# A change to a kernel

A Trainium2 kernel in Tile. Each change is traced through the code before it is run; then its result is given, and at the end why.

## The inputs

The reference program's inputs, by name, type and shape:

~~~text
L0_attn_x: float32 [2, 1024, 128]
L0_attn_Wq: float32 [128, 128]
L0_attn_Wk: float32 [128, 128]
L0_attn_Wv: float32 [128, 128]
L0_attn_Wo: float32 [128, 128]
L0_attn_Wd: float32 [1, 128]
L0_attn_bd: float32 [1]
L0_attn_out_scale: float32 [1]
L0_ffn_routers: float32 [4, 128, 16]
L0_ffn_W1: float32 [16, 128, 512]
L0_ffn_W2: float32 [16, 512, 128]
L1_attn_W_ctrl: float32 [128, 864]
L1_attn_b_ctrl: float32 [864]
L1_attn_W_block: float32 [64, 2, 2]
L1_attn_qconv_w: float32 [128, 4]
L1_attn_kconv_w: float32 [128, 4]
L1_attn_vconv_w: float32 [128, 4]
L1_attn_rms_m_w: float32 [8]
L1_attn_rms_v_w: float32 [128]
L1_attn_W_out: float32 [256, 128]
L1_attn_b_out: float32 [128]
L1_ffn_router_w: float32 [8, 128]
L1_ffn_router_b: float32 [8]
L1_ffn_expert_w: float32 [8, 128, 128]
L1_ffn_expert_b: float32 [8, 128]
~~~

## The kernel

This version passes the check below. Parts that the changes do not touch are left out, as marked.

~~~python
import math
from contextlib import ExitStack
import concourse.bass as bass
import concourse.tile as tile
from concourse import mybir
from concourse.masks import make_identity
from concourse._compat import with_exitstack
F32 = mybir.dt.float32
F16 = mybir.dt.float16
I32 = mybir.dt.int32
AF = mybir.ActivationFunctionType
ALU = mybir.AluOpType
# ... lines 13 to 15 left out
PE = mybir.EngineType.PE
ACT = mybir.EngineType.Activation
DVE = mybir.EngineType.DVE
POOL = mybir.EngineType.Pool
SP = mybir.EngineType.SP
P = 128
NB = 2
T = 1024
NT = NB * T // P
# ... lines 25 to 31 left out
TABLE = {AF.Sqrt: "sqrt_and_others", AF.Sigmoid: "sigmoid_and_others", AF.Silu: "silu_and_others", AF.Sin: "silu_and_others", AF.Tanh: "silu_and_others", AF.Ln: "natural_log_exp_and_others", AF.Exp: "natural_log_exp_and_others"}
class Net:
# ... lines 34 to 41 left out
    def constants(self):
        nc, cp = self.nc, self.const
        self.ident = cp.tile([P, P], F32, name="ident")
        make_identity(nc, self.ident)
# ... lines 46 to 50 left out
        nc.gpsimd.affine_select(out=tri, in_=ones, pattern=[[1, P]], compare_op=ALU.is_gt,
                                fill=0.0, base=0, channel_multiplier=-1)
# ... lines 53 to 65 left out
        nc.gpsimd.affine_select(out=low, in_=ones, pattern=[[-1, P]], compare_op=ALU.is_gt,
                                fill=0.0, base=0, channel_multiplier=1)
# ... lines 68 to 71 left out
    def ps(self, shape, dt=F32, tag="mm", bufs=2, name=None):
        return self.pps.tile(shape, dt, name=name or tag, tag=tag, bufs=bufs)
    def attn0_load(self):
# ... lines 75 to 80 left out
        nc.sync.dma_start(bd, ins["bd"].unsqueeze(0).to_broadcast([P, 1]))
        osc = w["osc"] = pool.tile([P, 1], F32, name="osc")
        nc.sync.dma_start(osc, ins["out_scale"].unsqueeze(0).to_broadcast([P, 1]))
    def attn0_prepare(self):
        nc, pool, w = self.nc, self.apool, self.aw
        p0 = self.ps([P, P], tag="h", bufs=3)
        nc.tensor.transpose(p0, w["Wo"], self.ident)
# ... lines 88 to 94 left out
        ps = self.ps([P, P], tag="h", bufs=3)
# ... lines 96 to 99 left out
    def attn0_decay(self, ld):
        nc, pool, w = self.nc, self.apool, self.aw
        nc.vector.tensor_scalar(ld, ld, w["bd"], None, ALU.add)
        self.act(ld, ld, AF.Exp, scale=-1.0)
        nc.vector.tensor_scalar(ld, ld, 1.0, None, ALU.add)
        nc.vector.reciprocal(ld, ld)
        self.act(ld, ld, AF.Ln, bias=self.eps8)
        dist = pool.tile([P, T], F32, name="dist", tag="dist")
        nc.gpsimd.iota(dist.bitcast(I32), pattern=[[-1, T]], base=T - P - 1, channel_multiplier=1)
        nc.vector.tensor_scalar(dist, dist.bitcast(I32), 0.0, None, ALU.max)
        self.dist, self.ld = dist, ld
    def decay(self, b):
        nc, pool, dist, ld = self.nc, self.apool, self.dist, self.ld
        wts = []
        for i in range(8):
            wt = pool.tile([P, (i + 1) * P], F32, name=f"wt{i}", tag=f"wt{i}", bufs=2)
            self.act(wt, dist[:, (7 - i) * P:], AF.Exp, scale=ld[:, 8 * b + i:8 * b + i + 1])
            nc.gpsimd.tensor_tensor(wt[:, i * P:(i + 1) * P], wt[:, i * P:(i + 1) * P], self.low, ALU.mult)
            wts.append(wt)
        return wts
    def attn0_inputs(self, xnT):
        nc, pool = self.nc, self.apool
        v2 = self.v2 = pool.tile([P, NT, P], F32, name="v2")
        gT = self.gT = pool.tile([P, NB * T], F32, name="gT")
        for h in range(4):
# ... lines 125 to 128 left out
            nc.scalar.copy(v2[:, 4 * h:4 * h + 4, :], ps)
            ps = self.ps([P, 512], tag="h", bufs=3)
            nc.tensor.matmul(ps, self.aT, xnT[:, 512 * h:512 * (h + 1)], start=True, stop=True)
            nc.scalar.copy(gT[:, 512 * h:512 * (h + 1)], ps)
            yield
    def attn0(self, xnT, put, b, tb):
# ... lines 135 to 138 left out
        def scores(i):
            k = min(4, i + 1 - first)
            ps = self.ps([P, k * P], tag="h", bufs=3)
            s0 = b * T + i * P
            t0 = b * T + first * P
            nc.tensor.matmul(ps, self.gT[:, s0:s0 + P], xnT[:, t0:t0 + k * P], start=True, stop=True)
            pt[i] = pool.tile([P, k * P], F32, name="pt", tag="pt", bufs=2)
            nc.vector.tensor_tensor(pt[i], ps, self.wt[b][i][:, first * P:(first + k) * P], ALU.mult)
        scores(first)
        for i in range(first, 8):
# ... lines 149 to 151 left out
            for j in range(min(4, i + 1 - first)):
                nc.tensor.matmul(op[:, j, :], pt[i][:, j * P:(j + 1) * P], self.v2[:, 8 * b + i, :],
                                 start=(i == first and j == 0), stop=(i == 7),
                                 skip_group_check=True)
        put(b, tb, op)
    def load_experts(self):
# ... lines 158 to 166 left out
        def load(q):
            e = slice(2 * q, 2 * q + 2)
# ... lines 169 to 171 left out
    def route(self, st, G, lg, wout, slot, wprev=None):
# ... lines 173 to 175 left out
        def over_e(a):
            return a.unsqueeze(2).to_broadcast([P, G, E])
        def over_g(a):
            return a.unsqueeze(1).to_broadcast([P, G, E])
# ... lines 180 to 200 left out
        self.act(th, d, AF.Tanh, scale=-0.5)
# ... lines 202 to 205 left out
        for i in range(G):
            k = G - i
            nc.tensor.matmul(pre[:, i + 1:, :], self.ones16,
                             oh[:, i:i + 1, :].to_broadcast([P, k, E]),
# ... lines 210 to 226 left out
    def scatter(self, out, slots, rows, G, bound):
        tc, nc = self.tc, self.nc
        key = out.tensor.name
        for j in range(G):
# ... lines 231 to 233 left out
            if key in self.scattered:
                tc.declare_no_dep(i.ins, group=key, reason="other rows")
            tc.add_to_no_dep_group(key, i.ins)
            self.scattered.add(key)
# ... lines 238 to 243 left out
    def ffn0_slots(self):
# ... lines 245 to 248 left out
        self.slots = [self.dram.tile([NS * P, RW], F32, name=f"rows{l}") for l in range(NL)]
        self.result = self.dram.tile([NT * P, P], F32, name="result")
        self.zero = lambda l: (
            nc.sync.dma_start(self.slots[l].rearrange("(n p) r -> p n r", p=P), z.unsqueeze(1).to_broadcast([P, NS, RW]))
            if l < NL else
            nc.sync.dma_start(self.result.rearrange("(n p) r -> p n r", p=P), z[:, 0:P].unsqueeze(1).to_broadcast([P, NT, P])))
    def ffn0(self, xnT, rows0, normalised, between):
# ... lines 256 to 260 left out
        with tc.manual_schedule(engines={PE, ACT, DVE}):
            next(normalised)
            prepare = self.attn0_prepare()
            next(prepare)
            ld = self.apool.tile([P, NT], F32, name="ld")
            for g in range(4):
# ... lines 267 to 270 left out
                slot = self.small.tile([P, 4], I32, name="slot", tag="slot", bufs=3)
                r = rows0[:, 4 * g:4 * g + 4, :]
                route = self.route(st, 4, lg[:, :, 1:], r[:, :, 128], slot)
                next(route)
                nc.vector.tensor_copy(ld[:, 4 * g:4 * g + 4], lg[:, :, 0])
                next(normalised, None)
                next(prepare, None)
                for _ in route:
                    pass
                self.scatter(self.slots[0], slot, r, 4, NS * P)
                next(inputs)
            self.attn0_decay(ld)
            for _ in between(-1):
                pass
# ... lines 285 to 288 left out
    def ffn0_layer(self, l, fill):
# ... lines 290 to 293 left out
        g, xT, yp, hp, act = {}, {}, {}, {}, {}
        def enter(q):
# ... lines 296 to 301 left out
            xp = self.ps([P, 3 * P], tag="mm", name="xT")
            for j in range(3):
                nc.tensor.transpose(xp[:, j * P:(j + 1) * P], g[q][:, j, 0:P], self.ident)
            xT[q] = pool.tile([P, 3 * P], F32, name="xT", tag="xT", bufs=2)
            nc.vector.tensor_copy(xT[q], xp)
        def up(i):
            q, u = divmod(i, 4)
            e, mp = 2 * q + u // 2, u % 2
            c = slice((u // 2) * CAP, (u // 2 + 1) * CAP)
            hp = self.ps([P, 2, CAP], tag="h", bufs=3)
            for m in range(2):
                w = slice((2 * mp + m) * P, (2 * mp + m + 1) * P)
                nc.tensor.matmul(hp[:, m, :], self.w1[:, e, w], xT[q][:, c], start=True, stop=True)
            act[i] = pool.tile([P, 2, CAP], F32, name="a", tag="a", bufs=3)
            self.act(act[i], hp, AF.Silu)
        def down(i):
            q, u = divmod(i, 4)
            e, mp = 2 * q + u // 2, u % 2
            c = slice((u // 2) * CAP, (u // 2 + 1) * CAP)
# ... lines 321 to 325 left out
        def leave(q):
            gate = g[q][:, :, 128]
            yT = pool.tile([P, 3 * P], F32, name="yT", tag="yT", bufs=2)
            nc.scalar.copy(yT, yp[q])
# ... lines 330 to 332 left out
            if not last:
# ... lines 334 to 338 left out
                next(route)
# ... lines 340 to 344 left out
            rp = self.ps([P, 3, P], tag="mm", name="rowsp")
            for j in range(3):
                nc.tensor.transpose(rp[:, j, :], yT[:, j * P:(j + 1) * P], self.ident)
            yield
            yield
            for _ in route:
                pass
            nc.vector.tensor_tensor(rows[:, :, 0:P], rp, gate.unsqueeze(2).to_broadcast([P, 3, P]), ALU.mult)
# ... lines 353 to 359 left out
        for i in range(4 * Q):
# ... lines 361 to 366 left out
            if leaving:
                next(leaving, None)
            if u == 3:
                leaving = leave(q)
                next(leaving)
        for _ in leaving:
            next(fill, None)
        if not last:
            self.fullest(st, l + 1)
        for _ in fill:
            pass
    def act(self, out, in_, func, **kw):
        tc, nc = self.tc, self.nc
        def after(i, j):
            tc.add_manual_dep(i.ins, j.ins.name, mybir.DependencyInfo(mybir.DependencyClass.NoSync, mybir.DependencyReason.DATA),
                              reason="tables")
        key = TABLE[func]
        if key != self.tables[0]:
            load = nc.scalar.preload_act_table_set(key)
            for j in self.tables[2]:
                after(load, j)
            self.tables = (key, load, [])
        i = nc.scalar.activation(out, in_, func, **kw)
        after(i, self.tables[1])
        self.tables[2].append(i)
        return i
    def blocks(self, cp):
# ... lines 394 to 396 left out
        first = nc.gpsimd.affine_select(out=m, in_=ones3, pattern=[[-8, 16], [0, 8]], compare_op=ALU.is_ge,
                                fill=0.0, base=0, channel_multiplier=1)
# ... lines 399 to 401 left out
        nc.gpsimd.affine_select(out=m, in_=m, pattern=[[8, 16], [0, 8]], compare_op=ALU.is_ge,
                                fill=0.0, base=7, channel_multiplier=-1)
        self.block = m.rearrange("p h i -> p (h i)")
        self.nblock = cp.tile([P, P], F32, name="nblock")
        nc.vector.tensor_scalar(self.nblock, self.block, -1.0, None, ALU.mult)
        id3 = self.ident.rearrange("p (h i) -> p i h", h=16)
        u = self.unit = cp.tile([P, 8], F32, name="unit")
# ... lines 409 to 417 left out
        self.eps12 = col("eps12", 1e-12)
        self.eps6 = col("eps6", 1e-6)
# ... lines 420 to 427 left out
    def load_l1(self, pool, tmp):
# ... lines 429 to 438 left out
        for col, k in enumerate(("q", "k", "v")):
            put(col, 0, P, bcol[off[k]:off[k] + P].unsqueeze(1))
        for col, k in ((3, "a"), (4, "be")):
            put(col, 0, P, bcol[off[k]:off[k] + 16].unsqueeze(1).to_broadcast([16, 8]).rearrange("h (i o) -> h i o", o=1))
        for hb in range(2):
            put(5, 64 * hb, 64, bcol[off["ug"] + hb:off["ug"] + P:2].unsqueeze(1))
            put(6, 64 * hb, 64, bcol[off["cand"] + hb:off["cand"] + P:2].unsqueeze(1))
            put(9, 64 * hb, 64, bcol[off["ang"]:off["ang"] + 64].unsqueeze(1))
        g["conv"] = pool.tile([P, 3, 4], F32, name="convw")
        for i, k in enumerate(("qconv_w", "kconv_w", "vconv_w")):
# ... lines 449 to 456 left out
        for hb in range(2):
            s = slice(64 * hb, 64 * hb + 64)
# ... lines 459 to 461 left out
        nc.sync.dma_start(g["rm"], ins["rms_m_w"].unsqueeze(0).to_broadcast([16, 8]).rearrange("h (i o) -> h i o", o=1))
        g["ogb"] = pool.tile([1, P], F32, name="ogb")
        nc.sync.dma_start(g["ogb"], bcol[off["og"]:off["og"] + P].unsqueeze(0))
        g["bout"] = pool.tile([1, P], F32, name="bout")
        nc.sync.dma_start(g["bout"], ins["b_out"].unsqueeze(0))
# ... lines 467 to 469 left out
        nc.sync.dma_start(g["rb"], ins["router_b"].unsqueeze(0))
# ... lines 471 to 474 left out
    def prep_l1(self, pool):
# ... lines 476 to 486 left out
        for h in range(2):
            ps = self.ps([P, 4, P])
            for j in range(4):
                nc.tensor.transpose(ps[:, j, :], g["ew"][:, 4 * h + j, :], self.ident)
            nc.scalar.copy(ewT[:, 4 * h:4 * h + 4, :], ps)
        ps = self.ps([P, 8])
        nc.tensor.transpose(ps, g["rw"], self.ident[0:8, 0:8])
        rwT = g["rwT"] = pool.tile([P, 8], F32, name="rwT")
        nc.scalar.copy(rwT, ps)
        g["wuc"] = pool.tile([P, 2, P], F32, name="wuc")
        for i, key in enumerate(("ug", "cand")):
            nc.vector.tensor_copy(g["wuc"][:, i].rearrange("p (c n) -> p c n", c=2),
                                  W[:, off[key]:off[key] + P].rearrange("p (n c) -> p c n", c=2))
        g["rep"] = pool.tile([P, 2, 16, 8], F32, name="rep")
        for i, key in enumerate(("a", "be")):
            nc.vector.tensor_copy(g["rep"][:, i], W[:, off[key]:off[key] + 16].unsqueeze(2).to_broadcast([P, 16, 8]))
        for i, key in enumerate(("q", "k", "v")):
            if key not in self.PE_CONV:
                continue
            wt = g["taps_" + key] = pool.tile([P, 4, P], F32, name=f"taps_{key}")
            for j in range(4):
                nc.vector.tensor_scalar(wt[:, j, :], self.ident, g["conv"][:, i, j:j + 1], None, ALU.mult)
            ps = self.ps([P, 4, P])
            for j in range(4):
                nc.tensor.matmul(ps[:, j, :], self.ones, wt[:, j, :], start=True, stop=True)
            nc.vector.tensor_tensor(wt, ps, W[:, off[key]:off[key] + P].unsqueeze(1).to_broadcast([P, 4, P]), ALU.mult)
        cb = g["cb"] = pool.tile([P, 3, 4], F32, name="convb")
        cs = pool.tile([P, 3, 4], F32, name="convs")
        w = g["conv"]
        nc.vector.tensor_copy(cs[:, :, 0:1], w[:, :, 0:1])
        for j in range(1, 4):
            nc.vector.tensor_tensor(cs[:, :, j], cs[:, :, j - 1], w[:, :, j], ALU.add)
        nc.vector.tensor_tensor(cb[:, :, 3], cs[:, :, 3], g["b"][:, 0:3], ALU.mult)
        for t in range(3):
# ... lines 521 to 547 stand in the diff
        o = self.off[key]
        ps = self.ps([P, T], tag=f"t{b}", bufs=1)
# ... lines 550 to 555 stand in the diff
            d = 3 - j
            nc.vector.scalar_tensor_tensor(y[:, d:], ps[:, 0:T - d], w[:, i, j:j + 1], y[:, d:], ALU.mult, ALU.add)
        nc.vector.tensor_tensor(y[:, 0:3], y[:, 0:3], g["cb"][:, i, 0:3], ALU.add)
        yield
        self.act(y, y, AF.Silu)
# ... lines 561 to 578 stand in the diff
        H = 512
        r = pool.tile([P, 2, H], F32, name=f"{key}_{b}", tag=f"vec_{key}", bufs=2 if key == "c" else 1)
        for h in range(2):
            ps = self.ps([P, H])
            nc.tensor.matmul(ps, g["wuc"][:, i], xT[:, H * h:H * (h + 1)], start=True, stop=True)
            d = slice(64 * h, 64 * h + 64)
            for c in range(2):
                self.act(r[d, c], ps[64 * c:64 * c + 64, :], func, bias=g["b"][64 * c:64 * c + 64, 5 + i:6 + i])
        return r
    def vec_angles(self, b, xT, pool):
        nc, g = self.nc, self.l1
        H = 512
        ang = pool.tile([P, H], F32, name=f"ang_{b}", tag="vec_ang")
        ps = self.ps([P, H])
        for h in range(2):
            nc.tensor.matmul(ps[64 * h:64 * h + 64, :], g["W"][:, self.off["ang"]:self.off["ang"] + 64],
                             xT[:, H * h:H * (h + 1)], start=True, stop=True)
        nc.scalar.activation(ang, ps, AF.Identity, bias=g["b"][:, 9:10])
        t = pool.tile([P, H], F32, name="ang_n", tag="vec_t", bufs=2)
        magic = 12582912.0
        nc.vector.tensor_scalar(t, ang, 1.0 / (2 * math.pi), magic, ALU.mult, ALU.add)
        nc.vector.tensor_scalar(t, t, magic, None, ALU.subtract)
        yield
        hi = 6.28125
        nc.vector.scalar_tensor_tensor(ang, t, -hi, ang, ALU.mult, ALU.add)
        nc.vector.scalar_tensor_tensor(ang, t, -(2 * math.pi - hi), ang, ALU.mult, ALU.add)
# ... lines 605 to 608 left out
    def vec_sin(self, b, ang, t, pool):
# ... lines 610 to 613 left out
        self.act(ang, t, AF.Sin, scale=-1.0, bias=self.halfpi)
        return sa, ang
    def vec_scan(self, b, r, pool, v):
# ... lines 617 to 623 left out
        for j in range(2):
            a, b_ = wb[:, 2 * j:2 * j + 1], wb[:, 2 * j + 1:2 * j + 2]
            nb = nwb[:, 2 * j + 1:2 * j + 2]
            for i, (x, y, s) in enumerate(((ca, sa, nb), (sa, ca, b_))):
                nc.scalar.activation(m[:, i, j, :], x, AF.Copy, scale=a)
                nc.vector.scalar_tensor_tensor(m[:, i, j, :], y, s, m[:, i, j, :], ALU.mult, ALU.add)
                yield
                tt(m[:, i, j, :], m[:, i, j, :], r["u"][:, i], ALU.mult)
                yield
        for c in range(2):
            t = pool.tile([P, H], F32, name="vec_n", tag="vec_t", bufs=2)
            nc.scalar.activation(t, r["u"][:, c], AF.Copy, scale=-1.0, bias=1.0)
            tt(d[:, c, :], d[:, c, :], t, ALU.mult)
            yield
        def compose(z, m, d, L, C):
            def at(t_):
                return slice(t_, L * C, C)
            nc.vector.tensor_copy(z[:, :, 0:2, at(0)], m[:, :, :, at(0)])
            nc.vector.tensor_copy(z[:, :, 2, at(0)], d[:, :, at(0)])
            for s in range(1, C):
                p = [pool.tile([P, 2, 3, L], F32, name=f"vp{i}", tag=f"vp{i}_{L}", bufs=2) for i in range(2)]
                for i in range(2):
# ... lines 646 to 653 stand in the diff
        yield from compose(z1, m, d, 64, 8)
        e1 = z1[:, :, :, 7::8]
        z2 = pool.tile([P, 2, 3, 64], F32, name="vec_z2", tag="vec_z2")
        yield from compose(z2, e1[:, :, 0:2, :], e1[:, :, 2, :], 8, 8)
        e2 = z2[:, :, :, 7::8]
        z3 = pool.tile([P, 2, 3, 8], F32, name="vec_z3", tag="vec_z3")
        yield from compose(z3, e2[:, :, 0:2, :], e2[:, :, 2, :], 1, 8)
        def apply(out, z, st, tmp):
            tt(out, z[:, :, 0], st[:, 0:1].to_broadcast(out.shape), ALU.mult)
            tt(tmp, z[:, :, 1], st[:, 1:2].to_broadcast(out.shape), ALU.mult)
            tt(out, out, tmp, ALU.add)
            tt(out, out, z[:, :, 2], ALU.add)
        s3 = pool.tile([P, 2, 1], F32, name="vec_s3", tag="vec_s3")
        nc.vector.memset(s3, 0.0)
        nc.vector.tensor_copy(s3[64:P], z3[0:64, :, 2, 7:8])
        s2 = pool.tile([P, 2, 9], F32, name="vec_s2", tag="vec_s2")
        t2 = pool.tile([P, 2, 8], F32, name="vec_t2", tag="vec_t2")
        nc.vector.tensor_copy(s2[:, :, 0:1], s3)
        apply(s2[:, :, 1:9], z3, s3.to_broadcast([P, 2, 8]), t2)
        s1 = pool.tile([P, 2, 65], F32, name="vec_s1", tag="vec_s1")
        t1 = pool.tile([P, 2, 64], F32, name="vec_t1", tag="vec_t1")
        nc.vector.tensor_copy(s1[:, :, 0:1], s3)
        def grp(x, n, s):
            return x.rearrange("p c (n s) -> p c n s", s=s)
        zg = z2.rearrange("p c k (n s) -> p c k n s", s=8)
        for c in range(2):
            for k in range(2):
                o, sb = (s1[:, c, 1:65], t1[:, c])[k], s2[:, k, 0:8]
                tt(o.rearrange("p (n s) -> p n s", s=8), zg[:, c, k], sb.unsqueeze(2).to_broadcast([P, 8, 8]), ALU.mult)
        tt(s1[:, :, 1:65], s1[:, :, 1:65], t1, ALU.add)
        tt(s1[:, :, 1:65], s1[:, :, 1:65], z2[:, :, 2, :], ALU.add)
        yield
        t0 = m[:, 0]
        zg = z1.rearrange("p c k (n s) -> p c k n s", s=8)
        for c in range(2):
            for k in range(2):
                o, sb = (v[:, c], t0[:, c])[k], s1[:, k, 0:64]
                tt(o.rearrange("p (n s) -> p n s", s=8), zg[:, c, k], sb.unsqueeze(2).to_broadcast([P, 64, 8]), ALU.mult)
                yield
# ... lines 693 to 699 stand in the diff
        d = dict(b=b, x=pp[:, 0], z=pp[:, 1], pool=pool, zl=zl)
# ... lines 701 to 723 stand in the diff
    def delta_step(self, d, r, s):
        nc, pool, b = self.nc, d["pool"], d["b"]
        x, z = d["x"], d["z"]
        if s % 4 == 0:
            d["vx"] = d["vn"]
        nc.tensor.matmul(x[:, :, 0:8], self.block, d["vx"][:, s % 4], start=True, stop=False, skip_group_check=True)
        nc.tensor.matmul(x, self.nblock, d["pr"], start=False, stop=True, skip_group_check=True)
        za = pool.tile([P, 32, 16], F32, name="za", tag=f"za{b}", bufs=1)
        nc.gpsimd.tensor_tensor(za, d["zs"], self.delta_over(r["a"], s), ALU.mult)
# ... lines 733 to 739 stand in the diff
        nc.scalar.copy(zs, z)
    def delta_q(self, d, r, s):
        if s % 2 == 0:
            d["rp"] = d["pool"].tile([P, 2, 32, 16], F32, name="rp", tag=f"rp{d['b']}", bufs=2)
        self.nc.gpsimd.tensor_tensor(d["rp"][:, s % 2], d["zs"], self.delta_over(r["q"], s), ALU.mult)
        if s % 2 == 1:
            d["next"] = (s, d["rp"].rearrange("p s n (w j) -> p j s w n", w=2))
    def delta_read(self, d, h):
        nc = self.nc
        if h == 0:
            d["rd"] = d["next"], self.ps([P, 2, 2, 32], tag="r", bufs=2)
        (s, rp), ps = d["rd"]
        for j in range(4 * h, 4 * h + 4):
            nc.tensor.matmul(ps, self.colsel[:, j].rearrange("p h i -> p (h i)"), rp[:, j], start=(j == 0), stop=(j == 7))
        if h == 1:
            rq = d["rq"].rearrange("p w (n s) -> p s w n", s=32)
            for w in range(2):
                nc.scalar.copy(rq[:, s - 1:s + 1, w], ps[:, :, w])
    def delta_chain(self, d, pool):
        nc, b = self.nc, d["b"]
        L = 32
        zs = d["zs"]
        pt = pool.tile([P, L, P], F32, name="pt", tag=f"pT{b}", bufs=1)
        st = d["st"] = pool.tile([P, L, 8], F32, name="st", tag=f"st{b}", bufs=1)
        nc.gpsimd.memset(st[:, 0], 0.0)
        nc.gpsimd.tensor_copy(st[:, 1], zs[:, 0, 0:8])
        for g in range(8):
            n = slice(4 * g, 4 * g + 4)
            px = pool.tile([P, 4, 16, 8], F32, name="px", tag="px", bufs=4)
            (nc.vector if g % 3 < 2 else nc.gpsimd).tensor_tensor(
                px, zs[:, n, 8:16].unsqueeze(2).to_broadcast([P, 4, 16, 8]),
                self.mask8.unsqueeze(1).to_broadcast([P, 4, 16, 8]), ALU.mult)
            ps = self.ps([P, 4, P], tag="mm")
            for j in range(4):
                nc.tensor.transpose(ps[:, j, :], px[:, j].rearrange("p h i -> p (h i)"), self.ident)
            nc.scalar.copy(pt[:, n], ps)
            yield
        for n in range(1, L - 1):
            ps = self.ps([P, 8], tag="r", bufs=2)
            nc.tensor.matmul(ps, pt[:, n], st[:, n], start=True, stop=True)
            nc.vector.tensor_tensor(st[:, n + 1], ps, zs[:, n, 0:8], ALU.add)
            yield
    def delta_correct(self, d, pool):
        nc, b = self.nc, d["b"]
        L = 32
        se = pool.tile([P, L, 16, 8], F32, name="se", tag=f"pT{b}", bufs=1)
        pp = self.ps([P, T], tag=f"t{b}", bufs=1, name=f"cor{b}")
        rd = d["rq"][:, 0]
        for g in range(8):
            n = slice(4 * g, 4 * g + 4)
            (nc.vector if g % 3 < 2 else nc.gpsimd).tensor_tensor(
                se[:, n], d["st"][:, n].unsqueeze(2).to_broadcast([P, 4, 16, 8]),
                self.mask8.unsqueeze(1).to_broadcast([P, 4, 16, 8]), ALU.mult)
        for g in range(8):
            for j in range(4 * g, 4 * g + 4):
                c = slice(32 * j, 32 * j + 32)
                nc.tensor.matmul(pp[:, c], se[:, j].rearrange("p h i -> p (h i)"), d["rq"][:, 1, c], start=True, stop=True)
            if g % 4 == 3:
                c = slice(512 * (g // 4), 512 * (g // 4) + 512)
                nc.vector.tensor_tensor(rd[:, c], rd[:, c], pp[:, c], ALU.add)
            yield
    def out_gate(self, b, xT, gate):
        nc, g = self.nc, self.l1
        for q in range(2):
            og = self.ps([P, 4, P])
            for j in range(4):
                n = 4 * q + j
                nc.tensor.matmul(og[:, j, :], xT[:, n * P:(n + 1) * P], g["W"][:, self.off["og"]:self.off["og"] + P],
                                 start=(j == 0), stop=False, skip_group_check=True)
            nc.tensor.matmul(og, self.ones[0:1, :], g["ogb"].unsqueeze(1).to_broadcast([1, 4, P]), start=False, stop=True,
                             skip_group_check=True)
            self.act(gate[:, 4 * q:4 * q + 4], og, AF.Sigmoid)
            yield
    def ffn1(self, b, xT, x1, pool):
# ... lines 814 to 816 left out
        for n in range(N):
            nc.tensor.matmul(lg[:, n, :], xT[:, n * P:(n + 1) * P], g["rwT"], start=(n == 0), stop=False, skip_group_check=True)
        nc.tensor.matmul(lg, self.ones[0:1, :], g["rb"].unsqueeze(1).to_broadcast([1, N, 8]), start=False, stop=True,
                         skip_group_check=True)
# ... lines 821 to 825 left out
        nc.vector.tensor_tensor(d, lg, mx.unsqueeze(2).to_broadcast([P, N, 8]), ALU.subtract)
        nc.vector.scalar_tensor_tensor(sel, d, 0.0, self.rev16[:, 8:16].unsqueeze(1).to_broadcast([P, N, 8]),
                                       ALU.is_ge, ALU.mult)
        nc.vector.tensor_reduce(mx, sel, AX.X, ALU.max)
        nc.vector.tensor_tensor(sel, sel, mx.unsqueeze(2).to_broadcast([P, N, 8]), ALU.is_equal)
        self.act(d, d, AF.Exp)
        nc.vector.tensor_reduce(w, d, AX.X, ALU.add)
        self.act(w, w, AF.Ln)
        self.act(w, w, AF.Exp, scale=-1.0)
        nc.vector.tensor_tensor(sel, sel, w.unsqueeze(2).to_broadcast([P, N, 8]), ALU.mult)
        selT = pool.tile([8, N, P], F32, name=f"selT_{b}", tag="selT_")
        for q in range(2):
            ps = self.ps([8, 4, P])
            for j in range(4):
                nc.tensor.transpose(ps[:, j, :], sel[:, 4 * q + j, :], self.ident)
            nc.scalar.copy(selT[:, 4 * q:4 * q + 4], ps)
            yield
        ewT = g["ewT"].rearrange("p e o -> p (e o)")
        for n in range(N):
            xt = xT[:, n * P:(n + 1) * P]
            o = x1[:, 8 * b + n, :]
            eb = self.ps([P, P])
            nc.tensor.matmul(eb, selT[:, n, :], g["eb"], start=True, stop=True)
            nc.vector.tensor_tensor(o, o, eb, ALU.add)
            for h in range(2):
                y = self.ps([P, 4, P], tag=f"t{n % 2}", bufs=1)
                nc.tensor.matmul(y, xt, ewT[:, 512 * h:512 * (h + 1)], start=True, stop=True)
                for j in range(4):
                    nc.vector.scalar_tensor_tensor(o, y[:, j, :], sel[:, n, 4 * h + j:4 * h + j + 1], o,
                                                   ALU.mult, ALU.add)
                yield
    def vec_norm(self, b, vec, pool):
        nc = self.nc
        sq = pool.tile([P, 2, 512], F32, name="vec_sq", tag="vec_m")
        nc.scalar.activation(sq, vec, AF.Square)
        ps = self.ps([P, 512])
        for c in range(2):
            nc.tensor.matmul(ps, self.hblock, sq[:, c], start=(c == 0), stop=(c == 1))
        rs = pool.tile([P, 512], F32, name="vec_rs", tag="vec_t", bufs=2)
        self.act(rs, ps, AF.Ln, bias=self.eps6, scale=1.0 / P)
        self.act(rs, rs, AF.Exp, scale=-0.5)
# ... lines 867 to 873 stand in the diff
                n = 4 * q + j
                h, i = n // 4, n % 4
                for c in range(2):
                    nc.tensor.matmul(po[:, j], vec[:, c, i * P:(i + 1) * P], g["wo2h"][:, h, c, :],
                                     start=(j == 0 and c == 0), stop=False, skip_group_check=True)
            nc.tensor.matmul(po, self.ones[0:1, :], g["bout"].unsqueeze(1).to_broadcast([1, 4, P]), start=False, stop=False,
                             skip_group_check=True)
            for j in range(4):
                n = 4 * q + j
                nc.tensor.matmul(po[:, j], reads[:, n * P:(n + 1) * P], g["wo1"], start=False, stop=True,
                                 skip_group_check=True)
            s = slice(4 * q, 4 * q + 4)
            o = pool.tile([P, 4, P], F32, name="o1", tag="o1", bufs=2)
            nc.vector.tensor_tensor(o, po, gate[:, s], ALU.mult)
            nc.vector.tensor_tensor(o, o, x1[:, 8 * b + 4 * q:8 * b + 4 * q + 4, :], ALU.add)
            put(b, q, o)
    def layer1(self, x1, pool):
        tc, nc = self.tc, self.nc
        out = self.out.rearrange("b (n p) d -> p b n d", p=P)
        def put(b, q, o):
            (nc.sync, nc.scalar)[q].dma_start(out[:, b, 4 * q:4 * q + 4, :], o)
        xT = [pool.tile([P, T], F32, name=f"x1T_{b}") for b in range(NB)]
        r, d, v, gate = [{}, {}], {}, {}, {}
        rq = [pool.tile([P, 2, T], F32, name=f"rq{b}") for b in range(NB)]
        zl = [pool.tile([P, 32, 16], F32, name=f"zl{b}") for b in range(NB)]
        B = range(NB)
        with tc.tile_pool(name="vec", bufs=1) as vp:
# ... lines 901 to 920 stand in the diff
                            self.delta_read(d[b], h)
            with tc.tile_pool(name="scan", bufs=1) as dp, tc.manual_schedule(engines={PE, ACT, DVE, POOL}):
                self.tail1(d, xT, x1, v, gate, fill, put, vp, pool, dp)
    PE_CONV = ("v",)
    class Fill:
        def __init__(self, *gens):
            self.gens = list(gens)
        def add(self, gen):
            self.gens.append(gen)
        def pull(self, n=1):
            while n and self.gens:
                try:
                    next(self.gens[0])
                    n -= 1
                except StopIteration:
                    self.gens.pop(0)
        def drain(self):
            while self.gens:
                self.pull(1)
    def prep1(self, x1, xT, r, rq, vp, dp):
        nc = self.nc
        B = range(NB)
        c4 = vp.tile([P, 2, 3, 512], F32, name="c4", tag="vec_z1").rearrange("p a b c -> p (a b c)")[:, 0:NT * P]
# ... lines 944 to 947 left out
        anchor = dp.tile([P, 1], F32, name="anchor")
        self.tables = ("", None, [nc.scalar.copy(anchor, self.eps5)])
        st = vp.tile([P, NT, 6], F32, name="ln2_st")
        mv = vp.tile([P, NT, 2], F32, name="ln2_mv")
        rs = vp.tile([P, NT], F32, name="ln2_rs")
        def stats(g):
            s = slice(4 * g, 4 * g + 4)
            nc.vector.tensor_tensor(x1[:, s], x1[:, s], c4[:, s], ALU.add)
            for n in range(4 * g, 4 * g + 4):
                nc.vector.bn_stats(st[:, n, :], x1[:, n, :])
            for n in range(4 * g, 4 * g + 4):
                nc.vector.bn_aggr(mv[:, n, :], st[:, n, :])
        def factors(b):
            s = slice(8 * b, 8 * b + 8)
            self.act(rs[:, s], mv[:, s, 1], AF.Ln, bias=self.eps5)
            self.act(rs[:, s], rs[:, s], AF.Exp, scale=-0.5)
        def apply(b, g):
            ps = self.ps([P, 4 * P])
            xs = vp.tile([P, 4, P], F32, name="xn2", tag=("vec_t", "vec_ang")[g], bufs=2 - g)
            for j in range(4):
                n = 8 * b + 4 * g + j
                nc.vector.tensor_scalar(xs[:, j], x1[:, n, :], mv[:, n, 0:1], rs[:, n:n + 1], ALU.subtract, ALU.mult)
                nc.tensor.transpose(ps[:, j * P:(j + 1) * P], xs[:, j], self.ident)
            nc.scalar.copy(xT[b][:, 512 * g:512 * (g + 1)], ps)
        for b in B:
            r[b]["v"] = rq[b][:, 1]
            for key in ("k", "q", "a", "kb"):
# ... lines 975 to 1016 stand in the diff
        corr = [self.delta_correct(d[b], dp) for b in B]
        late = self.Fill()
        for b in B:
            late.add(self.ffn1(b, xT[b], x1, pool))
        for g in range(8):
            for b in B:
                next(scan[b])
                fill.pull(1)
        for s in range(31):
            for b in B:
                next(scan[b], None)
                if s % 1 == 0:
                    late.pull(1)
                fill.pull(1)
        fill.drain()
        late.drain()
        for b in B:
            self.vec_norm(b, v[b], vp)
        for b in B:
            for _ in corr[b]:
# ... lines 1037 to 1042 stand in the diff
            yield
            gate[b] = pool.tile([P, 8, P], F32, name=f"gate{b}")
            yield from self.out_gate(b, xT[b], gate[b])
            ang, t = yield from self.vec_angles(b, xT[b], vp)
            v[b] = self.vec_part(b, 1, xT[b], vp)
            yield
            sa, ca = self.vec_sin(b, ang, t, vp)
            yield
            yield from self.vec_scan(b, dict(u=u, c=v[b], sa=sa, ca=ca), vp, v[b])
    def ffn0_dense(self, rows):
        tc, nc, sm = self.tc, self.nc, self.small
        out = self.result
        tt = nc.vector.tensor_tensor
        with tc.tile_pool(name="dense", bufs=1) as pool:
            with tc.For_i(0, NT * P, P) as row:
                x = pool.tile([P, P], F32, name="dx", tag="dx")
                nc.sync.dma_start(x, rows[bass.ds(row, P), :])
                for l in range(NL):
                    ps = self.ps([P, P])
                    nc.tensor.transpose(ps, x, self.ident)
                    xT = pool.tile([P, P], F32, name="dxT", tag="dxT")
                    nc.vector.tensor_copy(xT, ps)
# ... lines 1065 to 1074 left out
                    nc.scalar.activation(d, d, AF.Exp)
# ... lines 1076 to 1080 left out
                    for e in range(E):
# ... lines 1082 to 1085 left out
                        nc.scalar.activation(a, hp, AF.Silu)
# ... lines 1087 to 1092 left out
    def normalised(self, x, rows, xT):
# ... lines 1094 to 1104 left out
        def root(g):
            s = slice(4 * g, 4 * g + 4)
            self.act(rs[:, s], mv[:, s, 1], AF.Sqrt, bias=self.eps5)
        def factors(g):
            s = slice(4 * g, 4 * g + 4)
            nc.vector.reciprocal(rs[:, s], rs[:, s])
            nc.vector.scalar_tensor_tensor(nm[:, s], mv[:, s, 0], -1.0, rs[:, s], ALU.mult, ALU.mult)
        def apply(g):
            for n in range(4 * g, 4 * g + 4):
                nc.scalar.activation(rows[:, n, 0:P], x[:, n, :], AF.Identity, bias=nm[:, n:n + 1], scale=rs[:, n:n + 1])
        def transpose(g):
            ps = self.ps([P, 4 * P])
            for j in range(4):
                nc.tensor.transpose(ps[:, j * P:(j + 1) * P], rows[:, 4 * g + j, 0:P], self.ident)
            nc.scalar.copy(xT[:, 512 * g:512 * (g + 1)], ps)
# ... lines 1120 to 1140 left out
    def run(self):
        tc, nc, ins = self.tc, self.nc, self.ins
        ctx = self.ctx
        main = ctx.enter_context(tc.tile_pool(name="main", bufs=1))
        x1 = main.tile([P, NT, P], F32, name="x1")
        xin = ins["x"].rearrange("b (n p) d -> p (b n) d", p=P)
        for g in range(4):
            nc.sync.dma_start(x1[:, 4 * g:4 * g + 4], xin[:, 4 * g:4 * g + 4])
        self.constants()
        late = ctx.enter_context(tc.tile_pool(name="late", bufs=1))
        with tc.tile_pool(name="ps0", bufs=1, space=PSUM) as self.pps, tc.tile_pool(name="w", bufs=1) as self.wpool, tc.tile_pool(name="f", bufs=1) as self.fpool:
            xnT = self.wpool.tile([P, NB * T], F32, name="xnT")
            with tc.tile_pool(name="a", bufs=1) as self.apool, tc.manual_schedule(engines={SP}):
# ... lines 1154 to 1163 left out
                def put(b, tb, op):
                    s = slice(8 * b + 4 * tb, 8 * b + 4 * tb + 4)
                    nc.vector.tensor_tensor(x1[:, s, :], x1[:, s, :], op, ALU.add)
                def between(l):
                    if l <= 0:
                        self.wt = getattr(self, "wt", []) + [self.decay(l + 1)]
# ... lines 1170 to 1178 left out
                self.ffn0(xnT, rows0, self.normalised(x1, rows0, xnT), between)
# ... lines 1180 to 1183 left out
            full = nc.values_load(fi, min_val=0, max_val=NB * T,
# ... lines 1185 to 1187 left out
        self.pps = ctx.enter_context(tc.tile_pool(name="ps1", bufs=1, space=PSUM))
        with tc.tile_pool(name="l1", bufs=1) as pool:
            self.layer1(x1, pool)
# ... lines 1191 to 1199 left out
def kernel(**inputs):
# ... lines 1201 to 1209 left out
    out = nc.dram_tensor("out_x", (NB, T, P), F32, kind="ExternalOutput").ap()
# ... lines 1211 to 1214 left out
~~~

## The check

Each version is built for the chip and then run in the instruction-level simulator with its race detector on. The run must end, and the outputs must be finite and agree with the reference within bounds. A version can fail by a data race, a semaphore race, a deadlock, NaN or inf, wrong values, a read of memory that it has not written, or a refusal by the build. The simulator fills memory that was never written with NaN and refuses most reads of bytes that still belong to an earlier tile. Tile gives a tile its slot at its first write; tiles of one tag take their slots in the order in which the code first writes them, while other ready work may be reordered; a deadlock over slots is found when the kernel is built.

## Change 1, to the kernel above

~~~diff
--- before.py
+++ after.py
@@ -521,27 +521,35 @@
             nc.vector.scalar_tensor_tensor(cb[:, :, t], cs[:, :, 2 - t], -1.0, g["b"][:, 0:3], ALU.mult, ALU.mult)
     def heads_norm(self, x, eps, scale, tp, tags=("sq", "ln"), pool=False):
         nc = self.nc
+        sq = tp.tile([P, 2, 512], F32, name="sq", tag=tags[0], bufs=self.BUFS.get(tags[0][:-1], 1))
+        ln = tp.tile([P, 2, 512], F32, name="ln", tag=tags[1], bufs=self.BUFS.get(tags[1][:-1], 1))
+        ps = [None, None]
         for h in range(2):
             s = slice(512 * h, 512 * (h + 1))
-            sq = tp.tile([P, 512], F32, name="sq", tag=tags[0], bufs=2)
             if pool:
-                nc.gpsimd.tensor_tensor(sq, x[:, s], x[:, s], ALU.mult)
+                nc.gpsimd.tensor_tensor(sq[:, h], x[:, s], x[:, s], ALU.mult)
             else:
-                nc.scalar.activation(sq, x[:, s], AF.Square)
-            ps = self.ps([P, 512])
-            nc.tensor.matmul(ps, self.block, sq, start=True, stop=True)
-            ln = tp.tile([P, 512], F32, name="ln", tag=tags[1], bufs=2)
-            self.act(ln, ps, AF.Ln, bias=eps, scale=scale)
-            self.act(ln, ln, AF.Exp, scale=-0.5)
-            (nc.gpsimd if pool else nc.vector).tensor_tensor(x[:, s], x[:, s], ln, ALU.mult)
-    def delta_gates(self, b, xT, r):
+                nc.scalar.activation(sq[:, h], x[:, s], AF.Square)
+            ps[h] = self.ps([P, 512])
+            nc.tensor.matmul(ps[h], self.block, sq[:, h], start=True, stop=True)
+        yield
+        for h in range(2):
+            self.act(ln[:, h], ps[h], AF.Ln, bias=eps, scale=scale)
+        for h in range(2):
+            self.act(ln[:, h], ln[:, h], AF.Exp, scale=-0.5)
+        yield
+        for h in range(2):
+            s = slice(512 * h, 512 * (h + 1))
+            (nc.gpsimd if pool else nc.vector).tensor_tensor(x[:, s], x[:, s], ln[:, h], ALU.mult)
+    def delta_gate(self, b, i, xT, r):
         nc, g = self.nc, self.l1
-        for i, name in enumerate(("a", "kb")):
-            for h in range(2):
-                s = slice(512 * h, 512 * (h + 1))
-                ps = self.ps([P, 512], tag="r")
-                nc.tensor.matmul(ps, g["rep"][:, i].rearrange("p h i -> p (h i)"), xT[:, s], start=True, stop=True)
-                self.act(r[name][:, s], ps, AF.Sigmoid, bias=g["b"][:, 3 + i:4 + i])
+        y = r[("a", "kb")[i]]
+        for h in range(2):
+            s = slice(512 * h, 512 * (h + 1))
+            ps = self.ps([P, 512], tag="r", bufs=2)
+            nc.tensor.matmul(ps, g["rep"][:, i].rearrange("p h i -> p (h i)"), xT[:, s], start=True, stop=True)
+            self.act(y[:, s], ps, AF.Sigmoid, bias=g["b"][:, 3 + i:4 + i])
+            yield
     def delta_conv(self, b, i, key, xT, y, pool):
         nc, g = self.nc, self.l1
         W, w = g["W"], g["conv"]
@@ -550,6 +558,7 @@
         for h in range(2):
             s = slice(512 * h, 512 * (h + 1))
             nc.tensor.matmul(ps[:, s], W[:, o:o + P], xT[:, s], start=True, stop=True)
+        yield
         nc.scalar.activation(y, ps, AF.Identity, scale=w[:, i, 3:4], bias=g["cb"][:, i, 3:4])
         yield
         for j in range(3):
@@ -561,18 +570,18 @@
     def delta_conv_pe(self, b, i, key, xT, y):
         nc, g = self.nc, self.l1
         wt = g["taps_" + key]
-        ps = self.ps([P, T], tag=f"t{b}", bufs=1)
         for h in range(2):
-            lo, hi = 512 * h, 512 * (h + 1)
+            lo = 512 * h
+            ps = self.ps([P, 512])
             for j in (3, 2, 1, 0):
                 d = 3 - j
                 s = max(lo, d)
-                nc.tensor.matmul(ps[:, s:hi], wt[:, j, :], xT[:, s - d:hi - d], start=(j == 3), stop=(j == 0),
+                nc.tensor.matmul(ps[:, s - lo:], wt[:, j, :], xT[:, s - d:lo + 512 - d], start=(j == 3), stop=(j == 0),
                                  skip_group_check=True)
-        nc.tensor.matmul(ps[:, 0:3], self.ident, g["cb"][:, i, 0:3], start=False, stop=True, skip_group_check=True)
-        yield
-        self.act(y, ps, AF.Silu, bias=g["cb"][:, i, 3:4])
-        yield
+            if h == 0:
+                nc.tensor.matmul(ps[:, 0:3], self.ident, g["cb"][:, i, 0:3], start=False, stop=True, skip_group_check=True)
+            self.act(y[:, lo:lo + 512], ps, AF.Silu, bias=g["cb"][:, i, 3:4])
+            yield
     def vec_part(self, b, i, xT, pool):
         nc, g = self.nc, self.l1
         key, func = (("u", AF.Sigmoid), ("c", AF.Silu))[i]
@@ -646,8 +655,7 @@
                     tt(p[i], z[:, i:i + 1, :, at(s - 1)].to_broadcast([P, 2, 3, L]),
                        m[:, :, i:i + 1, at(s)].to_broadcast([P, 2, 3, L]), ALU.mult)
                 tt(p[0][:, :, 2, :], p[0][:, :, 2, :], d[:, :, at(s)], ALU.add)
-                if L == 64:
-                    yield
+                yield
                 tt(z[:, :, :, at(s)], p[0], p[1], ALU.add)
                 yield
         z1 = pool.tile([P, 2, 3, H], F32, name="vec_z1", tag="vec_z1")
@@ -693,7 +701,7 @@
         tt(v, v, t0, ALU.add)
         yield
         tt(v, v, z1[:, :, 2, :], ALU.add)
-    def delta_start(self, b, pool, r, rq, zl):
+    def delta_start(self, b, pool, rq, zl):
         nc = self.nc
         L = 32
         pp = self.ps([P, 2, L, 16], tag=f"t{b}", bufs=1, name=f"xz{b}")
@@ -701,23 +709,24 @@
         zs = pool.tile([P, L, 16], F32, name="zs", tag=f"zs{b}", bufs=2)
         nc.gpsimd.memset(zs[:, :, 0:8], 0.0)
         nc.gpsimd.tensor_copy(zs[:, :, 8:16], self.unit.unsqueeze(1).to_broadcast([P, L, 8]))
-        nc.vector.tensor_copy(d["z"], zs)
+        nc.scalar.copy(d["z"], zs)
         d["zs"] = zs
         d["rq"] = rq
-        self.delta_v(d, r, 0)
-        self.delta_product(d, r, 0)
         return d
     def delta_over(self, a, s):
         return a.rearrange("p (n s) -> p n s", s=32)[:, :, s:s + 1].to_broadcast([P, 32, 16])
-    def delta_v(self, d, r, s):
-        vx = d["vn"] = d["pool"].tile([P, 4, 32, 8], F32, name="vx", tag=f"vx{d['b']}", bufs=2)
+    def delta_v(self, d, r, s, part=0):
+        nc = self.nc
+        if part == 0:
+            d["vn"] = d["pool"].tile([P, 4, 32, 8], F32, name="vx", tag=f"vx{d['b']}", bufs=2)
+        vx = d["vn"]
         v = r["v"].rearrange("p (n s) -> p s n", s=32)[:, s:s + 4, :]
         if s == 0:
-            self.nc.gpsimd.tensor_tensor(vx, v.unsqueeze(3).to_broadcast([P, 4, 32, 8]),
-                                         self.unit.unsqueeze(1).unsqueeze(1).to_broadcast([P, 4, 32, 8]), ALU.mult)
+            nc.gpsimd.tensor_tensor(vx, v.unsqueeze(3).to_broadcast([P, 4, 32, 8]),
+                                    self.unit.unsqueeze(1).unsqueeze(1).to_broadcast([P, 4, 32, 8]), ALU.mult)
             return
-        for j in range(8):
-            self.nc.scalar.activation(vx[:, :, :, j], v, AF.Copy, scale=self.unit[:, j:j + 1])
+        for j in range(2 * part, 2 * part + 2):
+            nc.scalar.activation(vx[:, :, :, j], v, AF.Copy, scale=self.unit[:, j:j + 1])
     def delta_product(self, d, r, s):
         d["pr"] = d["pool"].tile([P, 32, 16], F32, name="pr", tag=f"pr{d['b']}", bufs=1)
         self.nc.vector.tensor_tensor(d["pr"], d["z"], self.delta_over(r["k"], s), ALU.mult)
@@ -733,7 +742,9 @@
         if s >= 1:
             self.delta_q(d, r, s - 1)
         nc.vector.tensor_tensor(x, x, self.delta_over(r["kb"], s), ALU.mult)
+        yield
         nc.vector.tensor_tensor(z, x, za, ALU.add)
+        yield
         if s < 31:
             self.delta_product(d, r, s + 1)
         zs = d["zs"] = d["zl"] if s == 31 else pool.tile([P, 32, 16], F32, name="zs", tag=f"zs{b}", bufs=2)
@@ -867,7 +878,8 @@
         nc.vector.tensor_tensor(vec, vec, rs.unsqueeze(1).to_broadcast([P, 2, 512]), ALU.mult)
     def late_out(self, b, reads, vec, gate, x1, put, pool):
         nc, g = self.nc, self.l1
-        self.heads_norm(reads, self.eps6, 1.0 / 8, pool)
+        for _ in self.heads_norm(reads, self.eps6, 1.0 / 8, pool):
+            pass
         for q in range(2):
             po = self.ps([P, 4, P])
             for j in range(4):
@@ -901,20 +913,22 @@
             fill = self.Fill(self.fillers(xT, vp, pool, v, gate))
             with tc.tile_pool(name="delta", bufs=1) as dp:
                 with tc.manual_schedule(engines={PE, ACT, DVE, POOL}):
-                    self.prep1(x1, xT, r, rq, vp, dp)
+                    for step in self.prep1(x1, xT, r, rq, vp, dp):
+                        if step == "v":
+                            for b in B:
+                                d[b] = self.delta_start(b, dp, rq[b], zl[b])
+                                self.delta_v(d[b], r[b], 0)
                     for b in B:
-                        d[b] = self.delta_start(b, dp, r[b], rq[b], zl[b])
-                    for b in B:
-                        self.heads_norm(r[b]["q"], self.eps12, 1.0, dp, ("rp0", "rp1"), pool=True)
+                        self.delta_product(d[b], r[b], 0)
                     for s in range(32):
                         for b in B:
-                            self.delta_step(d[b], r[b], s)
+                            for _ in self.delta_step(d[b], r[b], s):
+                                if s >= 2:
+                                    fill.pull(1)
                             if s >= 3:
                                 self.delta_read(d[b], (s + 1) % 2)
-                            if s % 4 == 2 and s < 30:
-                                self.delta_v(d[b], r[b], s + 2)
-                            if s >= 2:
-                                fill.pull(1)
+                            if s < 28:
+                                self.delta_v(d[b], r[b], s // 4 * 4 + 4, s % 4)
                     for b in B:
                         self.delta_q(d[b], r[b], 31)
                         for h in (1, 0, 1):
@@ -975,42 +989,50 @@
                 r[b][key] = dp.tile([P, T], F32, name=f"{key}_{b}")
         def conv(b, key):
             i = "qkv".index(key)
-            if key in self.PE_CONV:
+            if key == "v" and b == 0:
                 yield from self.delta_conv_pe(b, i, key, xT[b], r[b][key])
             else:
                 yield from self.delta_conv(b, i, key, xT[b], r[b][key], dp)
         c = {(b, key): conv(b, key) for b in B for key in "kqv"}
+        gates = {(b, i): self.delta_gate(b, i, xT[b], r[b]) for b in B for i in range(2)}
+        def steps(*names):
+            for b, key in names:
+                next(c[b, key] if key in "kqv" else gates[b, int(key)], None)
         stats(0)
         stats(1)
         factors(0)
         stats(2)
         apply(0, 0)
         apply(0, 1)
-        next(c[0, "k"])
         stats(3)
         factors(1)
-        self.delta_gates(0, xT[0], r[0])
+        steps((0, "k"), (0, "k"))
+        steps((0, "0"), (0, "0"))
         apply(1, 0)
         apply(1, 1)
-        next(c[1, "k"])
-        next(c[0, "k"])
-        next(c[0, "v"])
-        self.delta_gates(1, xT[1], r[1])
-        next(c[1, "k"])
+        steps((0, "1"), (0, "1"))
+        steps((1, "k"), (0, "k"), (1, "k"))
+        steps((0, "q"), (0, "q"), (1, "k"))
+        steps((1, "0"), (1, "0"), (0, "q"))
+        steps((1, "1"), (1, "1"))
+        steps((1, "v"), (1, "v"), (1, "v"))
+        norms = [self.heads_norm(r[b]["k"], self.eps12, 1.0, dp, (f"rp{b}", f"rp{b}")) for b in B]
+        steps((0, "k"), (1, "k"))
         for b in B:
-            next(c[b, "k"], None)
-        next(c[0, "v"])
-        next(c[1, "v"])
-        next(c[0, "q"])
-        next(c[0, "q"])
-        next(c[1, "v"])
-        next(c[1, "q"])
-        next(c[1, "q"])
-        next(c[0, "q"], None)
-        next(c[1, "q"], None)
+            next(norms[b])
+        steps((0, "q"), (0, "v"))
+        steps((1, "q"), (1, "q"), (1, "v"))
+        steps((0, "v"), (1, "q"), (1, "q"))
+        yield "v"
         for b in B:
-            self.heads_norm(r[b]["k"], self.eps12, 1.0, dp, ("zs0", "zs1"))
+            next(norms[b])
+        for b in B:
+            next(norms[b], None)
             nc.vector.tensor_tensor(r[b]["kb"], r[b]["k"], r[b]["kb"], ALU.mult)
+        norms = [self.heads_norm(r[b]["q"], self.eps12, 1.0, dp, (f"rp{b}", f"rp{b}"), pool=True) for b in B]
+        for _ in range(3):
+            for b in B:
+                next(norms[b], None)
     def tail1(self, d, xT, x1, v, gate, fill, put, vp, pool, dp):
         B = range(NB)
         scan = [self.delta_chain(d[b], dp) for b in B]
@@ -1037,6 +1059,7 @@
                 pass
         for b in B:
             self.late_out(b, d[b]["rq"][:, 0], v[b], gate[b], x1, put, dp)
+    BUFS = {'zs': 2, 'rp': 2}
     def fillers(self, xT, vp, pool, v, gate):
         for b in range(NB):
             u = self.vec_part(b, 0, xT[b], vp)
~~~

### Trace

1. Hunks in order.
 - `heads_norm` becomes a three-part generator. `sq`, `ln` are [P,2,512] with bufs from `BUFS`, and two `ps` tiles of tag "mm" are held across the first yield.
 - `delta_gates` becomes the generator `delta_gate` (tag "r", bufs 2). `delta_conv` gets a yield after its matmuls.
 - `delta_conv_pe` leaves `t{b}` for one "mm" tile per half, with its Silu per half.
 - `compose` yields more.
 - `delta_start` copies zs to PSUM on ScalarE and no longer calls `delta_v` or `delta_product`. `delta_v` is cut in four parts. `delta_step` gets two yields.
 - `late_out` drains `heads_norm`. `layer1` iterates `prep1`.
 - `prep1` has a new order; v of b=1 goes through `delta_conv`. Norms use tags rp0 and rp1. `BUFS` is added.

2. `heads_norm` tags in SBUF. `(f"rp{b}", f"rp{b}")` gives bufs `BUFS.get("rp")` = 2 for both. A tile is 2*512*4 = 4096 bytes; `delta_q`'s rp is 2*32*16*4 = 4096 bytes, also bufs 2. For k: sq takes slot 0, ln slot 1. For q: sq takes slot 0, whose last reader is the k norm's matmul; ln takes slot 1, last read by the k multiply. Both readers are issued before. With default tags the keys "s" and "l" miss, so bufs is 1, and 1*4096 bytes equals the old 2*2048. SBUF closes.

3. PSUM budget. "mm" 2 banks, "r" 2 banks, t0 and t1 2 banks each ([P,1024] F32 is 4 KiB): 8 banks. No tag grows, so the space holds.

4. Convolution step counts. `delta_conv` now has parts: 1 matmuls, 2 Identity, 3 taps, 4 Silu. (0,k) gets 2, then 1, then 1 = 4. (1,k) gets 2, 1, 1 = 4. (0,q) gets 2, 1, 1. (1,q) gets 2 and 2. (1,v) gets 3 and 1. (0,v) gets 2, one per half. All values are complete at `yield "v"`.
 Tag t0: k's taps (part 3) precede q's matmuls. Tag t1: k's part 3 stands in the line `steps((0, "q"), (0, "q"), (1, "k"))`, before v's matmuls; v's part 3 stands before q's first. `xz{b}` then follows q's part 3. No holder on t0 or t1 blocks a later writer.

5. `delta_conv_pe` operands. h=0: j=3 covers `ps[:, 0:]` with start, and j=2 has d=1, s=1, reading `xT[:, 0:511]`: 511 columns against `ps[:, 1:]`, 511. h=1: lo=512, j=0 gives s=512, reading 509 to 1021, 512 columns. The identity matmul adds into columns 0 to 2 of a written bank. Shapes and accumulation are sound. Each half's tile is freed by its own Silu on ScalarE.

6. "mm" slots in the k norms. First part, for each h: `ps[h] = self.ps([P, 512])` and `nc.tensor.matmul(ps[h], self.block, sq[:, h], ...)`, then `yield`. The reader `self.act(ln[:, h], ps[h], AF.Ln, ...)` is in the second part.
 `prep1` runs `for b in B: next(norms[b])`. Call the tiles A0, A1 (b=0) and B0, B1 (b=1). That is four tiles on a tag with two slots. A0 and A1 take both. B0's first write needs A0 released, hence the Ln of b=0 done. Does that Ln sit where it can run?

7. What comes between. After the first parts: `steps((0, "q"), (0, "v"))`, then q and v of b=1, then `steps((0, "v"), (1, "q"), (1, "q"))`, then `yield "v"`, and only then `next(norms[b])` with the Ln. The step (0,"v") is `delta_conv_pe`: tile C on "mm", matmuls on TensorE, then `self.act(y[:, lo:lo + 512], ps, AF.Silu, ...)`.
 C is first written after A0, A1, B0, B1 in the code, and tiles of one tag are first written in code order. So C's matmul comes after B0's and B1's, and its Silu after that.

8. ScalarE order. The block is under `manual_schedule(engines={PE, ACT, DVE, POOL})`. How strictly that fixes the queues is not printed, so is there another edge? Yes, in `act`: at a key change `for j in self.tables[2]: after(load, j)` puts the table load behind every activation of the previous set, and `after(i, self.tables[1])` puts the new activation behind the load. Between C's Silu ("silu_and_others") and the Ln of A0 ("natural_log_exp_and_others") the key changes. The Silu is therefore in the list before that load, and the Ln of A0 comes after C's Silu. The Trainium skill's ScalarE page also has the active tables holding one set at a time, so the Ln needs its set loaded; the order itself comes from the edges in `act`.

9. The cycle. B0's matmul waits for the release of A0. The release waits for the Ln of A0. That Ln is behind the table load, which is behind C's Silu. C's Silu waits for C's matmul. C's first write comes after B0's first write on the same tag. Nothing in it is optional: `ps` is called with no `bufs`, so the default is 2. Could the Squares free anything? They write `sq` and touch no "mm" slot. Could an earlier "mm" tile give a spare slot? The tag has two slots, and A0 and A1 hold both until their Ln. The cycle stands.

10. The q norms for contrast. They also open four "mm" tiles, but between their first and second parts stands no work on "mm". TensorE blocks on B0 while ScalarE goes on to the Ln of b=0, since its A matmuls are ahead. GpSimd does the squares from SBUF. That instance drains.

11. `delta_v` parts. At s=0..3 it is called with target 4 and parts 0..3, columns 0-1, 2-3, 4-5, 6-7. `d["vx"] = d["vn"]` is taken at s=4. The last call is s=27: target 28, part 3. All eight columns are written before use. Part 0 at s=4 opens the second slot while the current vx is still read, bufs 2. For s=0 vx is filled at "v", after r["v"] is complete.

12. `delta_start` and `delta_step`. The copy into z is F32 to PSUM on ScalarE, a legal write. `delta_product` for s=0 now follows `prep1`, when the normalised k exists. The step's generator is run to its end by the for loop. Fill pulls rise to two per step for each batch; `fill.drain()` still takes the rest. "mm" tiles in fillers are each read soon after their matmul. Nothing fails here.

13. Weighing. SBUF slots, step counts, shapes and the split `delta_v` hold. The k norms ask for four "mm" tiles on two slots, with an "mm" user, (0,"v"), between write and read, and the table ordering pins the reader behind that user. This holds on every schedule and would be met when slots are assigned at build, before any simulated value. The forecast is a deadlock.

Verdict before the run: it deadlocks (chance of passing: 4 in 100).

### Result

The version deadlocked.

~~~text
DeadlockException: Deadlock detected!
Tile mm_4902 (needed by I-4903, InstMatmult from kernel.py::534) is waiting for a slot of tag 'mm' (without tag= or offset=, a tile's tag is its name) of pool 'ps1' (bufs=2); all of that tag's slots are held by mm_4894, mm_4897.
If the tiles on a line above must be live at the same time, raise bufs= for their tag or give some of them another tag.
  line 1234, in kernel: with tile.TileContext(nc, schedule_with_timeline_sim=True) as tc:
~~~

## Trying a fix

Steps 6 to 9 found it. Line 534 is the `heads_norm` matmul; mm_4894 and mm_4897 are A0 and A1, the two slots of 'mm' in 'ps1', and mm_4902 is B0. The repair tried here keeps `(0, "v")` out of the span between the k norms' matmuls and their Ln.

~~~diff
--- before.py
+++ after.py
@@ -1019,12 +1019,11 @@
         norms = [self.heads_norm(r[b]["k"], self.eps12, 1.0, dp, (f"rp{b}", f"rp{b}")) for b in B]
         steps((0, "k"), (1, "k"))
-        for b in B:
-            next(norms[b])
         steps((0, "q"), (0, "v"))
         steps((1, "q"), (1, "q"), (1, "v"))
         steps((0, "v"), (1, "q"), (1, "q"))
         yield "v"
-        for b in B:
-            next(norms[b])
+        for _ in range(2):
+            for b in B:
+                next(norms[b])
         for b in B:
             next(norms[b], None)
~~~

Both `(0, "v")` tiles are now read by their Silu before A0 opens. B0 still waits for the Ln of A0, but that Ln needs only the A matmuls and a table load behind finished Silus, as in step 10's q norms. No count or space grows, and the `delta_start` calls at "v" touch no "mm" tile. The remaining risk is a fault further on that the build never reached, in the split `delta_v` or the denser fill pulls. Chance of passing: 85 in 100.

The patched version passed the check.

The pass confirms the cause and the cure: the four k-norm tiles no longer have `(0, "v")` between write and read. It does not show that `(0, "v")` was the only obstacle: the patch also takes the matmuls, the Identity and the Silu of `(1, "q")` out of that span. If `manual_schedule` keeps TensorE and ScalarE in code order, which the printed text does not settle, those matmuls stand behind B0 and that Identity ahead of the Ln of A0. They would then close a like cycle without an "mm" tile, so moving `(0, "v")` alone might not have been enough. The pass proves no hunk alone, and the patched version was not run on a chip. The patch cures the fault; given up is the early placing of the k norms' Squares and matmuls among the last convolution steps. The q norms keep the same four-tile shape and passed, with no "mm" work in between, so no printed place needs mending.

## Why change 1 failed

Two rules decide it. The check states one: tiles of one tag are first written in code order. The other is how Tile releases a slot: it stays held until the tile's last reader is done. The table edge comes from the code of `act`.

Before the change, `heads_norm` read each `ps` with its Ln in the same pass of the loop, with no yield between, so no other user of the tag could come between write and read.

On a chip. The build stops while the instructions are being ordered, so no program exists and nothing reaches a chip.

The trace in hindsight. The forecast was right, by the same cause. Steps 6 to 9 decided it.

Step 11 is false in "Part 0 at s=4 opens the second slot". The first tile is made at `yield "v"`, the tile for target 4 at s=0 takes the second slot, and the tile for target 8 at s=4 returns to the first, last read at s=3. The conclusion is unaffected.

Step 8 left the strictness of `manual_schedule` open and used the `act` edges instead. Step 10's claim that the q norms drain is borne out: the patched version keeps them as they were, and its build found no deadlock. Its pass also settles the unchanged SBUF tags, step counts, `delta_v` parts and `delta_start` as far as the simulator goes.

To carry over. When a function becomes a generator, count the rotating PSUM tiles left unread at each yield over all instances. Compare that with the tag's slots, and look for other users of the tag, or ordering edges on the reader, between the yield and the read.
